# Row-maxima DMA moved from the Activation queue to the Sync queue as one transfer, stack filling split per operand, and the prologue and task schedule reordered

A Trainium2 kernel in raw Bass, reviewed for correctness before it was run.

## The reference

~~~python
import numpy as np
import jax
import jax.numpy as jnp
def _softmax(x, axis=-1):
    return jax.nn.softmax(x, axis=axis)
def _gelu(x):
    return jax.nn.gelu(x, approximate=True)
def _silu(x):
    return jax.nn.silu(x)
def _sigmoid(x):
    return jax.nn.sigmoid(x)
def _layernorm(x, axis=-1, eps=1e-05):
    m = jnp.mean(x, axis=axis, keepdims=True)
    v = jnp.var(x, axis=axis, keepdims=True)
    return (x - m) / jnp.sqrt(v + eps)
def _scatter_add(tgt, idx, src, axis=0):
    return tgt.at[idx].add(src)
def _segment_sum(src, seg, n):
    return jax.ops.segment_sum(src, seg, n)
kernel_name = 'mk_xattn_seq_d1_seqx_r4_4a12cb'
def setup_inputs(seed: int=0):
    np.random.seed(seed)
    _w = jnp.asarray
    def _rec_inputs():
        import jax
        import jax.numpy as jnp
        _rk = jax.random.key(seed)
        x = -0.000296 + 1 * jax.random.normal(jax.random.fold_in(_rk, 1), (4, 512, 320), jnp.float32)
        _lenS = 512 - jax.random.randint(jax.random.fold_in(_rk, 7), (4,), 0, max(1, 512 // 4) + 1, jnp.int32)
        _lenS2 = 512 - jax.random.randint(jax.random.fold_in(_rk, 8), (4,), 0, max(1, 512 // 4) + 1, jnp.int32)
        _ctx_2048P = jax.random.normal(jax.random.fold_in(_rk, 11), (4, 16, 512), jnp.float32)
        _ctx_2048c = jax.random.dirichlet(jax.random.fold_in(_rk, 511), 0.3 * jnp.ones((16,), jnp.float32), (4, 512))
        _ctx_2048t = jnp.einsum('bsk,bkd->bsd', _ctx_2048c, _ctx_2048P)
        _ctx_2048t = _ctx_2048t * jax.lax.rsqrt(jnp.mean(jnp.square(_ctx_2048t)) + 1e-12) * 0.953939
        ctx_2048 = 0.00118529 + 0.99962 * (_ctx_2048t + 0.3 * jax.random.normal(jax.random.fold_in(_rk, 611), (4, 512, 512), jnp.float32))
        fside_Bx4x4_0 = jax.random.uniform(jax.random.fold_in(_rk, 12), (4, 4, 4), jnp.float32, 0.0, 0.981965)
        return (x, ctx_2048, fside_Bx4x4_0)
    x, ctx_2048, fside_Bx4x4_0 = _rec_inputs()
    def _L0_xattn_setup():
        import jax, jax.numpy as jnp
        import numpy as np
        HEADS = 20
        NUM_IP_TOKENS = 4
        NUM_DUMMY_TOKENS = 4
        IP_SCALE = 1.0
        ASPECT_RATIO = 1.0
        NEG = -10000.0
        def _grid_hw(seq_len, aspect_ratio):
            width = int((seq_len / aspect_ratio) ** 0.5)
            height = seq_len // width
            while width * height != seq_len:
                if width * height < seq_len:
                    width += 1
                else:
                    width -= 1
                height = seq_len // width
            return (height, width)
        def _sdpa(q, k, v, mask=None):
            dh = q.shape[-1]
            scores = jnp.einsum('bhqd,bhkd->bhqk', q, k) / jnp.sqrt(jnp.asarray(dh, q.dtype))
            if mask is not None:
                scores = scores + mask
            probs = jax.nn.softmax(scores, axis=-1)
            return jnp.einsum('bhqk,bhkd->bhqd', probs, v)
        def _split_heads(x, heads):
            b, l, d = x.shape
            return x.reshape(b, l, heads, d // heads).transpose(0, 2, 1, 3)
        def _merge_heads(x):
            b, h, l, dh = x.shape
            return x.transpose(0, 2, 1, 3).reshape(b, l, h * dh)
        def _ip_mask(bbox, batch_size, seq_len, dtype):
            M = bbox.shape[1]
            height, width = _grid_hw(seq_len, ASPECT_RATIO)
            x = jnp.linspace(0.0, 1.0, width, dtype=dtype)
            y = jnp.linspace(0.0, 1.0, height, dtype=dtype)
            yg, xg = jnp.meshgrid(y, x, indexing='ij')
            xg = xg.reshape(-1)
            yg = yg.reshape(-1)
            x1, y1, x2, y2 = (bbox[..., 0:1], bbox[..., 1:2], bbox[..., 2:3], bbox[..., 3:4])
            inside = (xg >= x1) & (xg <= x2) & (yg >= y1) & (yg <= y2)
            ip_mask = jnp.where(inside, 0.0, NEG).astype(dtype)
            ip_mask = jnp.transpose(ip_mask, (0, 2, 1))[:, None]
            ip_mask = jnp.repeat(ip_mask, NUM_IP_TOKENS // M, axis=-1)
            dummy = jnp.where(jnp.any(inside, axis=1), NEG, 0.0).astype(dtype)
            dummy = jnp.repeat(dummy[:, None, :, None], NUM_DUMMY_TOKENS, axis=-1)
            return jnp.concatenate([dummy, ip_mask], axis=-1)
        key = jax.random.key(seed)
        ks = jax.random.split(key, 12)
        B, S, D, C = (4, 1024, 320, 512)
        text_len, M = (77, 4)
        hidden_states = jax.random.normal(ks[0], (B, S, D), jnp.float32)
        encoder_hidden_states = jax.random.normal(ks[1], (B, text_len + NUM_IP_TOKENS + NUM_DUMMY_TOKENS, C), jnp.float32)
        p1 = jax.random.uniform(ks[2], (B, M, 2), jnp.float32)
        p2 = jax.random.uniform(ks[3], (B, M, 2), jnp.float32)
        bbox = jnp.concatenate([jnp.minimum(p1, p2), jnp.maximum(p1, p2)], axis=-1)
        s = 0.02
        w_q = jax.random.normal(ks[4], (D, D), jnp.float32) * s
        w_k = jax.random.normal(ks[5], (C, D), jnp.float32) * s
        w_v = jax.random.normal(ks[6], (C, D), jnp.float32) * s
        w_k_ip = jax.random.normal(ks[7], (C, D), jnp.float32) * s
        w_v_ip = jax.random.normal(ks[8], (C, D), jnp.float32) * s
        w_out = jax.random.normal(ks[9], (D, D), jnp.float32) * s
        b_out = jnp.zeros((D,), jnp.float32)
        return {'hidden_states': hidden_states, 'encoder_hidden_states': encoder_hidden_states, 'bbox': bbox, 'w_q': w_q, 'w_k': w_k, 'w_v': w_v, 'w_k_ip': w_k_ip, 'w_v_ip': w_v_ip, 'w_out': w_out, 'b_out': b_out}
    _L0_xattn_all = _L0_xattn_setup()
    _L0_xattn_in = {k: v for k, v in _L0_xattn_all.items() if k in ('w_q', 'w_k', 'w_v', 'w_k_ip', 'w_v_ip', 'w_out', 'b_out')}
    del _L0_xattn_all
    return {'x': x, 'ctx_2048': ctx_2048, 'fside_Bx4x4_0': fside_Bx4x4_0, 'L0_xattn_w_q': _L0_xattn_in['w_q'], 'L0_xattn_w_k': _L0_xattn_in['w_k'], 'L0_xattn_w_v': _L0_xattn_in['w_v'], 'L0_xattn_w_k_ip': _L0_xattn_in['w_k_ip'], 'L0_xattn_w_v_ip': _L0_xattn_in['w_v_ip'], 'L0_xattn_w_out': _L0_xattn_in['w_out'], 'L0_xattn_b_out': _L0_xattn_in['b_out']}
def reference(x, ctx_2048, fside_Bx4x4_0, L0_xattn_w_q, L0_xattn_w_k, L0_xattn_w_v, L0_xattn_w_k_ip, L0_xattn_w_v_ip, L0_xattn_w_out, L0_xattn_b_out):
    import jax
    import jax.numpy as jnp
    def _L0_xattn_ref(hidden_states, encoder_hidden_states, bbox, w_q, w_k, w_v, w_k_ip, w_v_ip, w_out, b_out):
        import jax, jax.numpy as jnp
        import numpy as np
        HEADS = 20
        NUM_IP_TOKENS = 4
        NUM_DUMMY_TOKENS = 4
        IP_SCALE = 1.0
        ASPECT_RATIO = 1.0
        NEG = -10000.0
        def _grid_hw(seq_len, aspect_ratio):
            width = int((seq_len / aspect_ratio) ** 0.5)
            height = seq_len // width
            while width * height != seq_len:
                if width * height < seq_len:
                    width += 1
                else:
                    width -= 1
                height = seq_len // width
            return (height, width)
        def _sdpa(q, k, v, mask=None):
            dh = q.shape[-1]
            scores = jnp.einsum('bhqd,bhkd->bhqk', q, k) / jnp.sqrt(jnp.asarray(dh, q.dtype))
            if mask is not None:
                scores = scores + mask
            probs = jax.nn.softmax(scores, axis=-1)
            return jnp.einsum('bhqk,bhkd->bhqd', probs, v)
        def _split_heads(x, heads):
            b, l, d = x.shape
            return x.reshape(b, l, heads, d // heads).transpose(0, 2, 1, 3)
        def _merge_heads(x):
            b, h, l, dh = x.shape
            return x.transpose(0, 2, 1, 3).reshape(b, l, h * dh)
        def _ip_mask(bbox, batch_size, seq_len, dtype):
            M = bbox.shape[1]
            height, width = _grid_hw(seq_len, ASPECT_RATIO)
            x = jnp.linspace(0.0, 1.0, width, dtype=dtype)
            y = jnp.linspace(0.0, 1.0, height, dtype=dtype)
            yg, xg = jnp.meshgrid(y, x, indexing='ij')
            xg = xg.reshape(-1)
            yg = yg.reshape(-1)
            x1, y1, x2, y2 = (bbox[..., 0:1], bbox[..., 1:2], bbox[..., 2:3], bbox[..., 3:4])
            inside = (xg >= x1) & (xg <= x2) & (yg >= y1) & (yg <= y2)
            ip_mask = jnp.where(inside, 0.0, NEG).astype(dtype)
            ip_mask = jnp.transpose(ip_mask, (0, 2, 1))[:, None]
            ip_mask = jnp.repeat(ip_mask, NUM_IP_TOKENS // M, axis=-1)
            dummy = jnp.where(jnp.any(inside, axis=1), NEG, 0.0).astype(dtype)
            dummy = jnp.repeat(dummy[:, None, :, None], NUM_DUMMY_TOKENS, axis=-1)
            return jnp.concatenate([dummy, ip_mask], axis=-1)
        B, S, D = hidden_states.shape
        residual = hidden_states
        end_pos = encoder_hidden_states.shape[1] - (NUM_IP_TOKENS + NUM_DUMMY_TOKENS)
        text = encoder_hidden_states[:, :end_pos]
        ip_h = encoder_hidden_states[:, end_pos:]
        q = _split_heads(hidden_states @ w_q, HEADS)
        k = _split_heads(text @ w_k, HEADS)
        v = _split_heads(text @ w_v, HEADS)
        out_text = _sdpa(q, k, v)
        out_text = _merge_heads(out_text)
        mask_ip = _ip_mask(bbox, B, S, hidden_states.dtype)
        k_ip = _split_heads(ip_h @ w_k_ip, HEADS)
        v_ip = _split_heads(ip_h @ w_v_ip, HEADS)
        out_ip = _merge_heads(_sdpa(q, k_ip, v_ip, mask=mask_ip))
        out = out_text + IP_SCALE * out_ip
        out = out @ w_out + b_out
        out = out + residual
        return out
    x = _L0_xattn_ref(x, ctx_2048, fside_Bx4x4_0, L0_xattn_w_q, L0_xattn_w_k, L0_xattn_w_v, L0_xattn_w_k_ip, L0_xattn_w_v_ip, L0_xattn_w_out, L0_xattn_b_out)
    return x
_drawn_inputs = setup_inputs
def setup_inputs(seed=0):
    import zlib
    import numpy as np
    out = dict(_drawn_inputs(seed))
    spreads = {'L0_xattn_b_out': (0.0, 0.1)}
    factors = {'L0_xattn_w_q': 6.026, 'L0_xattn_w_k': 8.0, 'L0_xattn_w_k_ip': 6.802}
    for name, (base, spread) in spreads.items():
        noise = np.random.default_rng([zlib.crc32(name.encode()), seed]).standard_normal(out[name].shape)
        drawn = base * np.exp(spread * noise) if base else spread * noise
        out[name] = jnp.asarray(drawn.astype(out[name].dtype))
    for name, factor in factors.items():
        out[name] = (out[name] * factor).astype(out[name].dtype)
    return out
~~~

## The kernel before

This version passed the check below.

Parts that the change does not touch are left out, as marked.

~~~python
import concourse.bass as bass
from concourse import mybir
from contextlib import ExitStack
def cross_attention_kernel(
    nc: bass.Bass,
    x: bass.AP,
    x_t: bass.AP,
    ctx_t: bass.AP,
    ctx_ip_t: bass.AP,
    bbox: bass.AP,
    w_q: bass.AP,
    w_k: bass.AP,
    w_v: bass.AP,
    w_k_ip: bass.AP,
    w_v_ip: bass.AP,
    w_out: bass.AP,
    b_out: bass.AP,
    grid: bass.AP,
    eye: bass.AP,
    out: bass.AP,
):
    fp32 = mybir.dt.float32
    bf16 = mybir.dt.bfloat16
    ALU = mybir.AluOpType
    ACT = mybir.ActivationFunctionType
    AX = mybir.AxisListType
    B, S, D = x.shape
    C = ctx_t.shape[1]
    H, DH, NIP = 20, D // 20, 8
    T = ctx_t.shape[2] - NIP
    NEG = -10000.0
    GH = 4
    NG = H // GH
    NT = 4
    QT, KT = S // NT, T // NT
    HT = 128 // DH
    NC = C // 128
    TILES = [(t, min(128, D - 128 * t)) for t in range((D + 127) // 128)]
    ND = len(TILES)
    PAIRS = [(0, 0), (1, 0), (2, 0), (0, 1), (1, 1), (0, 2), (1, 2)]
    SR = DH * len(PAIRS)
    STEPS, SLOTS = NG * NT, GH
    UNITS = STEPS * SLOTS
    LEAD = 6
    SCALE = float(DH) ** -0.5
    PLAN = {
        (0, 3): ("q", 0), (1, 1): ("pt", 0), (1, 3): ("k", 0), (2, 1): ("mt", 1), (2, 3): ("ips", 1),
        (3, 1): ("q", 1), (4, 1): ("pt", 1), (4, 3): ("k", 1), (5, 1): ("oip", 0), (6, 1): ("mt", 2),
        (6, 3): ("ips", 2), (7, 1): ("qk", 2), (7, 3): ("oip", 1), (8, 2): ("oip", 2),
        (9, 1): ("v", 0), (10, 1): ("mt", 3), (10, 2): ("f", 0), (10, 3): ("ips", 3),
        (11, 1): ("v", 1), (12, 2): ("f", 1), (13, 1): ("v", 2), (14, 1): ("mt", 4),
        (14, 3): ("ips", 4), (15, 1): ("v", 3), (16, 1): ("f", 2), (18, 1): ("mt", 0),
        (18, 3): ("ips", 0), (19, 3): ("f", 3),
    }
    FIRST = {(0, 1): ("kip", 0), (3, 3): ("vip", 0), (5, 1): ("ips_first", 0)}
    NEXT = ("q", "k", "qk", "v")
    LAST = ("pt", "oip", "f")
    PROLOGUE = ([("q", 0), ("k", 0), ("q", 1), ("k", 1), ("qk", 2)] + [("v", i) for i in range(NT)]
                + [("mt", 0)])
    EPILOGUE = ([("pt", 0), ("pt", 1)] + [("oip", i) for i in range(ND)]
                + [("f", i) for i in range(NT)])
    PROJ = [("q", 0), ("k", 0), ("q", 1), ("k", 1), ("qk", 2)]
    NP = len(PROJ)
    PROJ_OF = [(0, 1), (2, 3), (4,)]
    def plan(has_last, has_next):
        def kept(task):
            if task[0] in NEXT or task in (("mt", 0), ("ips", 0)):
                return has_next
            return has_last or task[0] not in LAST
        kept_tasks = {at: task for at, task in PLAN.items() if kept(task)}
        if not has_last:
            kept_tasks.update(FIRST)
            kept_tasks[5, 3] = kept_tasks.pop((2, 3))
        return kept_tasks
    def batch_of(task, b):
        if task[0] in NEXT or task in (("mt", 0), ("ips", 0)):
            return b + 1
        return b - 1 if task[0] in LAST else b
    class Turns:
        def __init__(self, tasks, half, odd):
            self.place = {task: n for n, task in enumerate(tasks)}
            self.half, self.odd, self.count = half, odd, len(tasks)
        def has(self, task):
            return task in self.place
        def bank(self, task):
            return (self.place[task] + self.odd) % 2
        def uses(self, task):
            return self.half + (self.place[task] + self.odd) // 2
        def done(self, task):
            return self.half * 2 + self.odd + self.place[task] + 1
    N0 = len(PROLOGUE)
    N1 = len(plan(False, True))
    NB = len(PLAN)
# ... lines 94 to 99 left out
    PRO = Turns(PROLOGUE, 0, 0)
    before_end = N0 + N1 + (B - 2) * NB + len(plan(True, False))
    EPI = Turns(EPILOGUE, before_end // 2, before_end % 2)
    ctx = ExitStack()
    with ctx:
        def sb(name, shape, dt=fp32):
            return ctx.enter_context(nc.sbuf_tensor(name, shape, dt))
        def pb(name):
            return ctx.enter_context(nc.psum_tensor(name, [128, 512], fp32))
        def sem(name):
            return ctx.enter_context(nc.semaphore(name))
# ... lines 111 to 129 left out
        P = sb("P", [KT, 2, GH, S])
# ... lines 131 to 154 left out
        parts_d = nc.dram_tensor("parts_scratch", [NP, 3, 128, S], bf16, kind="Internal").ap()
        kip_d = nc.dram_tensor("kip_scratch", [3, D, B * NIP], bf16, kind="Internal").ap()
        vip_d = nc.dram_tensor("vip_scratch", [B * NIP, D], fp32, kind="Internal").ap()
        den_d = nc.dram_tensor("den_scratch", [NG, GH, S], fp32, kind="Internal").ap()
        og_d = nc.dram_tensor("og_scratch", [NG, GH, 2, DH, S], fp32, kind="Internal").ap()
# ... lines 160 to 194 left out
        def _(sp):
            def load_x(b):
                for t, rows in TILES:
                    sp.dma_start(xT[0:rows, t, :], x_t[b, 128 * t:128 * t + rows]).then_inc(x_in, 16)
            def load_ctx(b):
                sp.dma_start(cT[:, :, :], ctx_t[b].rearrange("(c p) n -> p c n", p=128)).then_inc(c_in, 16)
            def store_parts(i, b):
                sp.wait_ge(parts_made, NP * b + i + 1)
                if not (isinstance(b, int) and b == 0):
                    sp.wait_ge(stacked[i // 2], 16 * 2 * len(PAIRS) * b)
                sp.dma_start(parts_d[i].rearrange("i r s -> r i s"), parts[:, i]).then_inc(parts_out[i], 16)
            def fill_stacks(t, b, units_done):
                for i in PROJ_OF[t]:
                    sp.wait_ge(parts_out[i], 16 * (b + 1))
                if units_done is None:
                    sp.wait_ge(zeroed_p, 2)
                else:
                    sp.wait_ge(st_done, units_done)
                rows = TILES[t][1]
                for kind, stack, width in ((0, qst, S), (1, kst, T)):
                    tile, r = (2 * t + kind, 0) if rows == 128 else (NP - 1, kind * rows)
                    for slot, pair in enumerate(PAIRS):
                        sp.dma_start(
                            stack[slot * DH:(slot + 1) * DH, t * HT:t * HT + rows // DH, :],
                            parts_d[tile, pair[kind], r:r + rows, 0:width].rearrange("(h d) s -> d h s", d=DH),
                        ).then_inc(stacked[t], 16)
            def place_output(b, g, tn=None):
                n = NG * b + g
                sp.wait_ge(og_made, n + 1)
                read = ("oip", g // 2)
                if g % 2 == 0 and tn is not None and tn.has(read):
                    sp.wait_ge(work_free[tn.bank(read)], tn.uses(read) + 1)
                sp.dma_start(og_d[g].rearrange("j c d s -> (j c d) s"), og[:, g % 2]).then_inc(og_out, 16)
                sp.wait_ge(og_out, 16 * (n + 1))
                t, r = g // 2, (g % 2) * GH * DH
                sp.dma_start(denc[:, g % 2, :], og_d[g, :, 1, 0].rearrange("j (r w) -> j r w", r=128 // GH)).then_inc(den_in, 16)
                sp.dma_start(num[r:r + GH * DH, t, :], og_d[g, :, 0]).then_inc(placed[t], 16)
            def spread_den(b, g):
                n = NG * b + g
# ... lines 234 to 237 left out
                sp.dma_start(den[r:r + GH * DH, t, :],
                             den_d[g].unsqueeze(1).broadcast_to([GH, DH, S])).then_inc(placed[t], 16)
            def load_residual(b):
                sp.dma_start(xres[:, :, :], x[b].rearrange("(n p) d -> p n d", p=QT)).then_inc(xres_in, 16)
            def store_output(b, i, tn):
                sp.wait_ge(work_free[tn.bank(("f", i))], tn.uses(("f", i)) + 1)
                sp.dma_start(out[b, i * QT:(i + 1) * QT], ob[:, i]).then_inc(stored, 16)
            def store_image_prompt(tn):
                sp.wait_ge(kip_parts, 1)
                for t, rows in TILES:
                    sp.dma_start(kip_d[:, 128 * t:128 * t + rows].rearrange("i r m -> r i m"),
                                 kipp[0:rows, :, t]).then_inc(kip_out, 16)
                sp.wait_ge(kip_out, 16 * ND)
                for slot, pair in enumerate(PAIRS):
                    sp.dma_start(kipst[slot * DH:(slot + 1) * DH, :, :],
                                 kip_d[pair[1]].rearrange("(h d) m -> d h m", d=DH)).then_inc(kip_in, 16)
                sp.wait_ge(work_free[tn.bank(("vip", 0))], tn.uses(("vip", 0)) + 1)
                sp.dma_start(vip_d, vips[:, :]).then_inc(vip_out, 16)
            def lay_blocks():
                sp.wait_ge(vip_out, 16)
                sp.wait_ge(zeroed_p, 3)
                for h in range(H):
                    t, r = h // HT, h % (2 * HT) * NIP
                    sp.dma_start(vblocks[r:r + NIP, :, t, h % HT * DH:(h % HT + 1) * DH],
                                 vip_d.rearrange("(b k) c -> k b c", k=NIP)[:, :, h * DH:(h + 1) * DH]).then_inc(vblocks_in, 16)
            def iteration(b, has_last, has_next):
                tn = turns(b, has_last, has_next)
                for s in range(STEPS):
                    if s == 0 and has_last:
                        place_output(b - 1, NG - 1)
                    if s == 1 and has_last:
                        fill_stacks(2, b, UNITS * b)
                    if s == 2 and has_last:
                        spread_den(b - 1, NG - 1)
                    if s > 4 and s % 4 == 0:
                        spread_den(b, s // 4 - 2)
                    if s == 1 and not has_last:
                        store_image_prompt(tn)
# ... lines 276 to 294 left out
                        fill_stacks(1, b + 1, UNITS * b + 64)
                        if not (isinstance(b, int) and b == B - 2):
                            sp.wait_ge(work_done, tn.done(("v", NT - 1)))
                            load_ctx(b + 2)
                    if s == STEPS - 1:
                        spread_den(b, NG - 2)
                if has_last:
                    store_output(b - 1, NT - 1, tn)
                load_residual(b)
            load_x(0)
            sp.dma_start(wq[:, 0:2, :], w_q[0:256].rearrange("(t p) d -> p t d", p=128)).then_inc(wq_in, 16)
            sp.dma_start(wq[0:TILES[-1][1], ND - 1, :], w_q[256:D]).then_inc(wq_in, 16)
            load_ctx(0)
            sp.dma_start(idf[:, :], eye).then_inc(eye_in, 16)
            for i in range(2):
                store_parts(i, 0)
            sp.dma_start(cipT[:, :, :], ctx_ip_t.rearrange("(c p) m -> p c m", p=128)).then_inc(cip_in, 16)
            fill_stacks(0, 0, None)
            for i in range(2, NP):
                store_parts(i, 0)
            fill_stacks(1, 0, None)
            fill_stacks(2, 0, None)
            sp.wait_ge(work_done, PRO.done(("v", NT - 1)))
            load_x(1)
            load_ctx(1)
            for t, rows in TILES:
                sp.dma_start(wo[0:rows, t, :], w_out[128 * t:128 * t + rows]).then_inc(wo_in, 16)
            sp.dma_start(bias[:, :], b_out.unsqueeze(0).broadcast_to([128, D])).then_inc(bias_in, 16)
            iteration(0, False, True)
            for b in range(1, B - 1):
                iteration(b, True, True)
# ... lines 326 to 331 left out
            for t in range(ND):
                sp.wait_ge(stacked[t], 16 * 2 * len(PAIRS) * B)
        @block.tensor
        def _(pe):
            def taken(task, tn):
                pe.wait_ge(work_free[tn.bank(task)], tn.uses(task) + 1)
            def task(which, b, tn):
                kind, i = which
                bank = work[tn.bank(which)]
                uses = tn.uses(which)
                if not (isinstance(uses, int) and uses == 0):
                    pe.wait_ge(work_free[tn.bank(which)], uses)
                if kind == "q":
                    if i == 0:
                        pe.wait_ge(x_in, 16 * ND * (b + 1))
                    for c in range(ND):
                        last = nc.tensor.matmul(bank[:, :], wq[:, c, 128 * i:128 * (i + 1)],
                                                xT[:, c, :], start=(c == 0), stop=(c == ND - 1))
                elif kind == "k":
                    if i == 0:
                        pe.wait_ge(c_in, 16 * (b + 1))
                    for c in range(NC):
                        last = nc.tensor.matmul(bank[:, :], wk[:, c, 128 * i:128 * (i + 1)],
# ... lines 355 to 366 left out
                elif kind == "mt":
                    pe.wait_ge(m_parts, NG * b + i + 1)
                    last = nc.tensor.transpose(bank[:, :].bitcast(bf16)[0:3 * GH * NT, 0:128], mparts[:, :], idb[:, :])
                elif kind in ("ips", "ips_first"):
                    if kind == "ips_first":
                        pe.wait_ge(kip_in, 16 * len(PAIRS))
                    for n in range(NT):
                        for j in range(GH):
# ... lines 375 to 379 left out
                elif kind == "pt":
                    pe.wait_ge(ip_probs, b + 1)
                    cols = min(128, H * NIP - 128 * i)
                    for n in range(NT):
                        last = nc.tensor.transpose(bank[0:cols, n * QT:(n + 1) * QT],
                                                   ipp[:, n, 128 * i:128 * i + cols], idf[:, :])
                elif kind == "oip":
                    if i == 0:
                        taken(("pt", 0), tn)
                        taken(("pt", 1), tn)
                        pe.wait_ge(vb_made, b + 1)
                    last = nc.tensor.matmul(bank[0:TILES[i][1], :], vb[:, i, 0:TILES[i][1]], pT[:, i // 2, :],
                                            start=True, stop=True)
# ... lines 393 to 399 left out
                elif kind == "kip":
                    pe.wait_ge(cip_in, 16)
                    pe.wait_ge(wip_in, 16)
                    for t, rows in TILES:
                        for c in range(NC):
# ... lines 405 to 407 left out
                elif kind == "vip":
                    pe.wait_ge(wip_in, 32)
                    for c in range(NC):
                        last = nc.tensor.matmul(bank[0:B * NIP, 0:D], cipT[:, c, :], wip[:, c, :],
                                                start=(c == 0), stop=(c == NC - 1))
                last.then_inc(work_done, 1)
            def st(b, s, j):
                g, kt = s // NT, s % NT
                h = g * GH + j
                i = UNITS * b + s * SLOTS + j
                if kt == 0 and j == 0:
                    pe.wait_ge(m_rows, 48 * (NG * b + g + 1))
                if not (isinstance(i, int) and i < 2):
                    pe.wait_ge(exp_done, i - 1)
                nc.tensor.matmul(st_bank[j % 2][0:KT, :], kst[:, h, kt * KT:(kt + 1) * KT], qst[:, h, :],
                                 start=True, stop=True).then_inc(st_done, 1)
            def mx(b, u, j):
                g, n = u // NT, u % NT
                h = g * GH + j
                i = UNITS * b + u * SLOTS + j
                if n == 0 and j == 0 and g % 2 == 0:
                    pe.wait_ge(stacked[g // 2], 16 * 2 * len(PAIRS) * (b + 1))
                if not (isinstance(i, int) and i < 2):
                    pe.wait_ge(mx_read, i - 1)
                nc.tensor.matmul(mx_bank[j % 2][:, 0:T], qst[0:SR, h, n * QT:(n + 1) * QT], kst[0:SR, h, :],
                                 start=True, stop=True).then_inc(mx_done, 1)
            def pv(b, s):
                g, kt = s // NT, s % NT
                if kt == 0:
                    pe.wait_ge(values_made, NG * b + g + 1)
                    earlier = NG * b + g - {0: 1, 1: 3}.get(g, 2)
                    if not (isinstance(earlier, int) and earlier < 0):
                        pe.wait_ge(og_made, earlier + 1)
                pe.wait_ge(exp_done, UNITS * b + (s + 1) * SLOTS)
                for j in range(GH):
                    last = nc.tensor.matmul(pv_bank[g % 2][32 * j:32 * (j + 1), :], vaug[:, kt, g * GH + j, :],
                                            P[:, s % 2, j, :], start=(kt == 0), stop=(kt == NT - 1))
                last.then_inc(pv_done, 1)
            def iteration(b, has_last, has_next):
# ... lines 447 to 460 left out
                            pv(b, s - 1)
                pv(b, STEPS - 1)
            pe.wait_ge(zeroed_v, 4)
            pe.wait_ge(wq_in, 32)
            for which in PROLOGUE:
                if which == ("k", 0):
                    pe.wait_ge(wk_in, 16)
                if which == ("v", 0):
                    pe.wait_ge(wv_in, 16)
                if which[0] == "v" and which[1] >= 2:
                    for u in (2 * which[1] - 4, 2 * which[1] - 3):
                        for j in range(SLOTS):
                            mx(0, u, j)
                if which == ("mt", 0):
                    pe.wait_ge(idb_made, 1)
                task(which, 0, PRO)
            pe.wait_ge(wo_in, 16 * ND)
            for u in range(NT, LEAD):
                for j in range(SLOTS):
                    mx(0, u, j)
            iteration(0, False, True)
            for b in range(1, B - 1):
                iteration(b, True, True)
# ... lines 484 to 487 left out
        def _(act):
            def copy_out(dst, src, which, tn):
                nc.scalar.activation(dst, src, ACT.Copy).then_inc(work_free[tn.bank(which)], 1)
            def task(which, b, tn):
                kind, i = which
                if kind in ("oip", "f"):
                    return
                bank = work[tn.bank(which)]
                act.wait_ge(work_done, tn.done(which))
                if which in PROJ:
                    n = PROJ.index(which)
                    if not (isinstance(b, int) and b == 0):
                        act.wait_ge(parts_out[n], 16 * b)
                    nc.scalar.activation(parts[:, n, 0, :], bank[:, :], ACT.Copy).then_inc(first_part, 1)
                elif kind == "v":
                    if i == 0 and not (isinstance(b, int) and b == 0):
                        act.wait_ge(values_made, NG * b)
                    copy_out(vst[:, i, :], bank[0:KT, 0:D], which, tn)
                elif kind == "mt":
                    n = NG * b + i
                    if not (isinstance(n, int) and n == 0):
                        act.wait_ge(m_rows, 48 * n)
                    copy_out(mT[:, :], bank[:, :].bitcast(bf16)[0:3 * GH * NT, 0:128], which, tn)
                    act.wait_ge(work_free[tn.bank(which)], tn.uses(which) + 1)
                    for k in range(3):
                        act.dma_start(
                            qst[SR + k:SR + k + 1, i * GH:(i + 1) * GH, :].rearrange("o h s -> o (h s)"),
                            mT[k * GH * NT:(k + 1) * GH * NT, :]).then_inc(m_rows, 16)
                elif kind in ("ips", "ips_first"):
                    if not (isinstance(b, int) and b == 0):
                        act.wait_ge(ip_masked, b)
                    nc.scalar.activation(ips[:, :, i * GH * NIP:(i + 1) * GH * NIP],
                                         bank[:, 0:NT * GH * NIP].rearrange("p (n c) -> p n c", n=NT),
                                         ACT.Copy, scale=SCALE).then_inc(work_free[tn.bank(which)], 1)
                elif kind == "pt":
                    cols = min(128, H * NIP - 128 * i)
                    copy_out(pT[0:cols, i, :], bank[0:cols, :], which, tn)
# ... lines 525 to 530 left out
            def exp(b, s, j):
                i = UNITS * b + s * SLOTS + j
                act.wait_ge(st_done, i + 1)
                step = STEPS * b + s
                if j == 0 and not (isinstance(step, int) and step < 2):
                    act.wait_ge(pv_done, step - 1)
                nc.scalar.activation(P[:, s % 2, j, :], st_bank[j % 2][0:KT, :], ACT.Exp,
                                     scale=SCALE).then_inc(exp_done, 1)
            def take_output(b, g):
                n = NG * b + g
                act.wait_ge(pv_done, NT * (n + 1))
                earlier = n - {0: 1, 1: 3}.get(g, 2)
                if not (isinstance(earlier, int) and earlier < 0):
                    act.wait_ge(og_out, 16 * (earlier + 1))
                nc.scalar.activation(og[:, g % 2, :], pv_bank[g % 2][:, :], ACT.Copy).then_inc(og_made, 1)
            def iteration(b, has_last, has_next):
                tn = turns(b, has_last, has_next)
                tasks = plan(has_last, has_next)
                for s in range(STEPS):
                    for j in range(SLOTS):
# ... lines 551 to 555 left out
                            take_output(b, s // NT - 1)
                        if (s, j) == (1, 2) and not has_last:
                            act.wait_ge(work_done, tn.done(("kip", 0)))
                            act.dma_start(wip[:, :, :], w_v_ip.rearrange("(c p) d -> p c d", p=128)).then_inc(wip_in, 16)
                        if (s, j) == (17, 0):
                            act.wait_ge(ip_shifted, b + 1)
                            nc.scalar.activation(ipp[:, :, :], ipp[:, :, :], ACT.Exp).then_inc(ip_exp, 1)
                take_output(b, NG - 1)
            act.dma_start(wk[:, :, :], w_k.rearrange("(c p) d -> p c d", p=128)).then_inc(wk_in, 16)
            act.dma_start(wv[:, :, :], w_v.rearrange("(c p) d -> p c d", p=128)).then_inc(wv_in, 16)
            act.dma_start(boxes[:, :, :, :].rearrange("p b m c -> p (b m c)"),
                          bbox.rearrange("b m c -> (b m c)").unsqueeze(0).broadcast_to([128, B * 16])).then_inc(box_in, 16)
            act.dma_start(gxy[:, :, :], grid.rearrange("(n p) c -> p n c", p=QT)).then_inc(box_in, 16)
            act.dma_start(wip[:, :, :], w_k_ip.rearrange("(c p) d -> p c d", p=128)).then_inc(wip_in, 16)
            for which in PROLOGUE:
                task(which, 0, PRO)
            iteration(0, False, True)
            for b in range(1, B - 1):
                iteration(b, True, True)
            iteration(B - 1, True, False)
            for which in EPILOGUE:
                task(which, B - 1, EPI)
        @block.vector
        def _(dve):
            def task(which, b, tn):
                kind, i = which
                if kind not in ("q", "k", "qk", "oip", "f", "kip"):
# ... lines 583 to 585 left out
                if which in PROJ:
                    p = PROJ.index(which)
                    n = NP * b + p
                    dve.wait_ge(first_part, n + 1)
                    if not (isinstance(n, int) and n < 2):
                        dve.wait_ge(parts_made, n if p == 0 else n - 1)
                    nc.vector.tensor_tensor(resid[:, p % 2, :], bank[:, :], parts[:, p, 0, :],
                                            ALU.subtract).then_inc(free, 1)
                    dve.wait_ge(free, tn.uses(which) + 1)
                    nc.vector.tensor_copy(parts[:, p, 1, :], resid[:, p % 2, :]).then_inc(second_part, 1)
                elif kind == "oip":
                    rows = TILES[i][1]
                    dve.wait_ge(work_done, tn.done(which))
                    dve.wait_ge(normed, ND * b + i + 1)
                    nc.vector.tensor_tensor(oT[0:rows, i, :], bank[0:rows, :], num[0:rows, i, :],
                                            ALU.add).then_inc(free, 1)
                elif kind == "f":
                    dve.wait_ge(work_done, tn.done(which))
                    if i == 0:
                        dve.wait_ge(res_made, b + 1)
                        if not (isinstance(b, int) and b == 0):
                            dve.wait_ge(stored, 16 * NT * b)
                    nc.vector.tensor_tensor(ob[:, i, :], bank[:, 0:D], xres[:, i, :], ALU.add).then_inc(free, 1)
                elif kind == "kip":
                    w = B * NIP
                    dve.wait_ge(kip_first, ND)
                    for t, rows in TILES:
                        nc.vector.tensor_tensor(kipr[0:rows, t], bank[0:rows, t * w:(t + 1) * w],
                                                kipp[0:rows, 0, t], ALU.subtract).then_inc(kip_step, 1)
                    dve.wait_ge(kip_step, ND)
                    for t, rows in TILES:
                        nc.vector.tensor_copy(kipp[0:rows, 1, t], kipr[0:rows, t]).then_inc(kip_step, 1)
                    dve.wait_ge(kip_step, 2 * ND)
                    for t, rows in TILES:
                        last = nc.vector.tensor_tensor(kipp[0:rows, 2, t], kipr[0:rows, t], kipp[0:rows, 1, t], ALU.subtract)
# ... lines 621 to 625 left out
            def row_max(b, u, j):
                n = u % NT
                i = UNITS * b + u * SLOTS + j
                dve.wait_ge(mx_done, i + 1)
                nc.vector.tensor_reduce(mrow[:, j * NT + n:j * NT + n + 1], mx_bank[j % 2][:, 0:T],
                                        axis=AX.X, op=ALU.max).then_inc(mx_read, 1)
            def cut_maxima(b, g):
                n = NG * b + g
                w = GH * NT
                dve.wait_ge(mx_read, UNITS * b + (g + 1) * NT * SLOTS)
                nc.vector.tensor_scalar(mparts[:, 0:w], mrow[:, :], -1.0, None, ALU.mult).then_inc(m_step, 1)
                dve.wait_ge(m_step, 3 * n + 1)
                nc.vector.scalar_tensor_tensor(out=mres[:, :], in0=mrow[:, :], scalar=-1.0, in1=mparts[:, 0:w],
                                               op0=ALU.mult, op1=ALU.subtract).then_inc(m_step, 1)
                dve.wait_ge(m_step, 3 * n + 2)
                nc.vector.tensor_copy(mparts[:, w:2 * w], mres[:, :]).then_inc(m_step, 1)
                dve.wait_ge(m_step, 3 * n + 3)
                nc.vector.tensor_tensor(mparts[:, 2 * w:3 * w], mres[:, :], mparts[:, w:2 * w],
                                        ALU.subtract).then_inc(m_parts, 1)
            def invert_den(b, g):
                dve.wait_ge(den_in, 16 * (NG * b + g + 1))
                nc.vector.reciprocal(denc[:, g % 2, :], denc[:, g % 2, :]).then_inc(den_inv, 1)
            def iteration(b, has_last, has_next):
                tn = turns(b, has_last, has_next)
                tasks = plan(has_last, has_next)
                for s in range(STEPS):
                    for j in range(SLOTS):
# ... lines 653 to 669 left out
                        if (s, j) == (16, 0):
                            dve.wait_ge(ip_masked, b + 1)
                            nc.vector.tensor_reduce(ipmax[:, :], ipp[:, :, :].rearrange("p n (h k) -> p (n h) k", k=NIP),
                                                    axis=AX.X, op=ALU.max).then_inc(ip_max, 1)
                        if (s, j) == (18, 0):
                            dve.wait_ge(ip_exp, b + 1)
                            nc.vector.tensor_reduce(ipden[:, :], ipp[:, :, :].rearrange("p n (h k) -> p (n h) k", k=NIP),
                                                    axis=AX.X, op=ALU.add).then_inc(ip_step, 1)
                            dve.wait_ge(ip_step, b + 1)
                            nc.vector.reciprocal(ipden[:, :], ipden[:, :]).then_inc(ip_inv, 1)
            for padded in (xT, wq, wo, oT):
                nc.vector.memset(padded[TILES[-1][1]:128, ND - 1, :], 0.0).then_inc(zeroed_v, 1)
            for which in PROLOGUE:
                if which[0] == "v" and which[1] >= 2:
                    for u in (2 * which[1] - 4, 2 * which[1] - 3):
                        for j in range(SLOTS):
                            row_max(0, u, j)
                if which == ("v", 0):
                    dve.wait_ge(eye_in, 16)
                    nc.vector.tensor_copy(idb[:, :], idf[:, :]).then_inc(idb_made, 1)
                if which == ("mt", 0):
                    cut_maxima(0, 0)
                task(which, 0, PRO)
            for u in range(NT, LEAD):
                for j in range(SLOTS):
                    row_max(0, u, j)
            dve.wait_ge(box_in, 32)
            for e, (corner, axis, op) in enumerate(((0, 0, ALU.is_ge), (1, 1, ALU.is_ge), (2, 0, ALU.is_le), (3, 1, ALU.is_le))):
                for b in range(B):
                    nc.vector.tensor_tensor(
                        cmp[:, e, 16 * b:16 * (b + 1)].rearrange("p (n m) -> p n m", n=NT),
                        gxy[:, :, axis:axis + 1].broadcast_to([128, NT, 4]),
                        boxes[:, b, :, corner].unsqueeze(1).broadcast_to([128, NT, 4]), op).then_inc(box_step, 1)
            dve.wait_ge(box_step, 4 * B)
            nc.vector.tensor_tensor(cmp[:, 0], cmp[:, 0], cmp[:, 1], ALU.mult).then_inc(box_step, 1)
            nc.vector.tensor_tensor(cmp[:, 2], cmp[:, 2], cmp[:, 3], ALU.mult).then_inc(box_step, 1)
            dve.wait_ge(box_step, 4 * B + 2)
            nc.vector.tensor_tensor(cmp[:, 0], cmp[:, 0], cmp[:, 2], ALU.mult).then_inc(box_step, 1)
            dve.wait_ge(box_step, 4 * B + 3)
            inside = cmp[:, 0].rearrange("p (n m) -> p n m", m=4)
            nc.vector.tensor_reduce(anyin[:, :], inside, axis=AX.X, op=ALU.max).then_inc(box_step, 1)
            mask_rows = mask[:, :, :, :].rearrange("p b n k -> p (b n) k")
            nc.vector.tensor_scalar(mask_rows[:, :, 4:8], inside, 1.0, -NEG, ALU.subtract, ALU.mult).then_inc(mask_made, 1)
            dve.wait_ge(box_step, 4 * B + 4)
            nc.vector.tensor_scalar(mask_rows[:, :, 0:4], anyin[:, :].unsqueeze(2).broadcast_to([128, B * NT, 4]),
                                    NEG, None, ALU.mult).then_inc(mask_made, 1)
            iteration(0, False, True)
            for b in range(1, B - 1):
                iteration(b, True, True)
            iteration(B - 1, True, False)
            invert_den(B - 1, NG - 1)
            for which in EPILOGUE:
                task(which, B - 1, EPI)
        @block.gpsimd
        def _(pool):
            def cut(p, b, tn):
                n = NP * b + p
                pool.wait_ge(second_part, n + 1)
                if not (isinstance(b, int) and b == 0):
                    pool.wait_ge(parts_out[p], 16 * b)
                nc.gpsimd.tensor_tensor(out=parts[:, p, 2, :], in0=resid[:, p % 2, :], in1=parts[:, p, 1, :],
                                        op=ALU.subtract).then_inc(parts_made, 1)
            def lay_values(b, g, tn):
                if g == 0:
                    for i in (NT - 2, NT - 1):
                        pool.wait_ge(work_free[tn.bank(("v", i))], tn.uses(("v", i)) + 1)
                if not (isinstance(b, int) and b == 0):
                    pool.wait_ge(pv_done, STEPS * (b - 1) + NT * (g + 1))
                nc.gpsimd.tensor_copy(
                    vaug[:, :, g * GH:(g + 1) * GH, 0:DH],
                    vst[:, :, g * GH * DH:(g + 1) * GH * DH].rearrange("p n (h d) -> p n h d", d=DH)).then_inc(values_made, 1)
            def normalise(b, t):
                rows = TILES[t][1]
                pool.wait_ge(placed[t], (b + 1) * (64 if t < 2 else 32))
                nc.gpsimd.tensor_tensor(out=num[0:rows, t], in0=num[0:rows, t], in1=den[0:rows, t],
                                        op=ALU.mult).then_inc(normed, 1)
# ... lines 746 to 751 left out
            def mask_scores(b, tn):
                pool.wait_ge(work_free[tn.bank(("ips", 4))], tn.uses(("ips", 4)) + 1)
                if tn.has(("pt", 1)):
                    pool.wait_ge(work_done, tn.done(("pt", 1)))
                for n in range(NT):
                    last = nc.gpsimd.tensor_tensor(
# ... lines 758 to 822 left out
_INS = ['fside_Bx4x4_0', 'L0_xattn_w_q', 'L0_xattn_w_k', 'L0_xattn_w_v',
        'L0_xattn_w_k_ip', 'L0_xattn_w_v_ip', 'L0_xattn_w_out', 'L0_xattn_b_out']
def kernel(**inputs):
# ... lines 826 to 831 left out
    def give(name, a):
        arrays[name] = a
        args.append(nc.dram_tensor(name, a.shape, _mybir.dt.from_np(a.dtype), kind="ExternalInput").ap())
# ... lines 835 to 853 left out
    args.append(nc.dram_tensor("out_0_dram", shape, _mybir.dt.float32, kind="ExternalOutput").ap())
# ... lines 855 to 858 left out
~~~

## The change

The change takes the three small DMAs that place the cut row maxima into `qst` off the Activation engine. The Sync engine now issues one three-row DMA from `put_maxima`, and the `m_rows` counts drop from 48 to 16 per head group. `fill_stacks` is split so that each stack waits only for its own projection tile. The startup is reordered so that the first stacks, the first maxima and the `w_q` load arrive sooner, and the `mt` transposes move one slot later in the plan.

~~~diff
--- before.py
+++ after.py
@@ -43,14 +43,14 @@
     UNITS = STEPS * SLOTS
     LEAD = 6
     SCALE = float(DH) ** -0.5
     PLAN = {
-        (0, 3): ("q", 0), (1, 1): ("pt", 0), (1, 3): ("k", 0), (2, 1): ("mt", 1), (2, 3): ("ips", 1),
-        (3, 1): ("q", 1), (4, 1): ("pt", 1), (4, 3): ("k", 1), (5, 1): ("oip", 0), (6, 1): ("mt", 2),
+        (0, 3): ("q", 0), (1, 1): ("pt", 0), (1, 3): ("k", 0), (2, 2): ("mt", 1), (2, 3): ("ips", 1),
+        (3, 1): ("q", 1), (4, 1): ("pt", 1), (4, 3): ("k", 1), (5, 1): ("oip", 0), (6, 2): ("mt", 2),
         (6, 3): ("ips", 2), (7, 1): ("qk", 2), (7, 3): ("oip", 1), (8, 2): ("oip", 2),
-        (9, 1): ("v", 0), (10, 1): ("mt", 3), (10, 2): ("f", 0), (10, 3): ("ips", 3),
-        (11, 1): ("v", 1), (12, 2): ("f", 1), (13, 1): ("v", 2), (14, 1): ("mt", 4),
-        (14, 3): ("ips", 4), (15, 1): ("v", 3), (16, 1): ("f", 2), (18, 1): ("mt", 0),
+        (9, 1): ("v", 0), (10, 2): ("mt", 3), (10, 1): ("f", 0), (10, 3): ("ips", 3),
+        (11, 1): ("v", 1), (12, 2): ("f", 1), (13, 1): ("v", 2), (14, 2): ("mt", 4),
+        (14, 3): ("ips", 4), (15, 1): ("v", 3), (16, 1): ("f", 2), (18, 2): ("mt", 0),
         (18, 3): ("ips", 0), (19, 3): ("f", 3),
     }
     FIRST = {(0, 1): ("kip", 0), (3, 3): ("vip", 0), (5, 1): ("ips_first", 0)}
     NEXT = ("q", "k", "qk", "v")
@@ -60,9 +60,8 @@
     EPILOGUE = ([("pt", 0), ("pt", 1)] + [("oip", i) for i in range(ND)]
                 + [("f", i) for i in range(NT)])
     PROJ = [("q", 0), ("k", 0), ("q", 1), ("k", 1), ("qk", 2)]
     NP = len(PROJ)
-    PROJ_OF = [(0, 1), (2, 3), (4,)]
     def plan(has_last, has_next):
         def kept(task):
             if task[0] in NEXT or task in (("mt", 0), ("ips", 0)):
                 return has_next
@@ -202,23 +201,30 @@
                 sp.wait_ge(parts_made, NP * b + i + 1)
                 if not (isinstance(b, int) and b == 0):
                     sp.wait_ge(stacked[i // 2], 16 * 2 * len(PAIRS) * b)
                 sp.dma_start(parts_d[i].rearrange("i r s -> r i s"), parts[:, i]).then_inc(parts_out[i], 16)
-            def fill_stacks(t, b, units_done):
-                for i in PROJ_OF[t]:
-                    sp.wait_ge(parts_out[i], 16 * (b + 1))
+            def fill_stack(kind, t, b, units_done):
+                rows = TILES[t][1]
+                tile, r = (2 * t + kind, 0) if rows == 128 else (NP - 1, kind * rows)
+                stack, width = (qst, S) if kind == 0 else (kst, T)
+                sp.wait_ge(parts_out[tile], 16 * (b + 1))
                 if units_done is None:
                     sp.wait_ge(zeroed_p, 2)
                 else:
                     sp.wait_ge(st_done, units_done)
-                rows = TILES[t][1]
-                for kind, stack, width in ((0, qst, S), (1, kst, T)):
-                    tile, r = (2 * t + kind, 0) if rows == 128 else (NP - 1, kind * rows)
-                    for slot, pair in enumerate(PAIRS):
-                        sp.dma_start(
-                            stack[slot * DH:(slot + 1) * DH, t * HT:t * HT + rows // DH, :],
-                            parts_d[tile, pair[kind], r:r + rows, 0:width].rearrange("(h d) s -> d h s", d=DH),
-                        ).then_inc(stacked[t], 16)
+                for slot, pair in enumerate(PAIRS):
+                    sp.dma_start(
+                        stack[slot * DH:(slot + 1) * DH, t * HT:t * HT + rows // DH, :],
+                        parts_d[tile, pair[kind], r:r + rows, 0:width].rearrange("(h d) s -> d h s", d=DH),
+                    ).then_inc(stacked[t], 16)
+            def fill_stacks(t, b, units_done):
+                fill_stack(0, t, b, units_done)
+                fill_stack(1, t, b, units_done)
+            def put_maxima(g, tn):
+                which = ("mt", g)
+                sp.wait_ge(work_free[tn.bank(which)], tn.uses(which) + 1)
+                sp.dma_start(qst[SR:SR + 3, g * GH:(g + 1) * GH, :].rearrange("i h s -> i (h s)"),
+                             mT[:, :]).then_inc(m_rows, 16)
             def place_output(b, g, tn=None):
                 n = NG * b + g
                 sp.wait_ge(og_made, n + 1)
                 read = ("oip", g // 2)
@@ -262,8 +268,10 @@
                                  vip_d.rearrange("(b k) c -> k b c", k=NIP)[:, :, h * DH:(h + 1) * DH]).then_inc(vblocks_in, 16)
             def iteration(b, has_last, has_next):
                 tn = turns(b, has_last, has_next)
                 for s in range(STEPS):
+                    if s % 4 == 2 and tn.has(("mt", (s + 2) // 4 % NG)):
+                        put_maxima((s + 2) // 4 % NG, tn)
                     if s == 0 and has_last:
                         place_output(b - 1, NG - 1)
                     if s == 1 and has_last:
                         fill_stacks(2, b, UNITS * b)
@@ -300,20 +308,23 @@
                         spread_den(b, NG - 2)
                 if has_last:
                     store_output(b - 1, NT - 1, tn)
                 load_residual(b)
-            load_x(0)
             sp.dma_start(wq[:, 0:2, :], w_q[0:256].rearrange("(t p) d -> p t d", p=128)).then_inc(wq_in, 16)
             sp.dma_start(wq[0:TILES[-1][1], ND - 1, :], w_q[256:D]).then_inc(wq_in, 16)
+            load_x(0)
             load_ctx(0)
             sp.dma_start(idf[:, :], eye).then_inc(eye_in, 16)
-            for i in range(2):
+            store_parts(0, 0)
+            fill_stack(0, 0, 0, None)
+            store_parts(1, 0)
+            fill_stack(1, 0, 0, None)
+            for i in range(2, NP):
                 store_parts(i, 0)
             sp.dma_start(cipT[:, :, :], ctx_ip_t.rearrange("(c p) m -> p c m", p=128)).then_inc(cip_in, 16)
-            fill_stacks(0, 0, None)
-            for i in range(2, NP):
-                store_parts(i, 0)
             fill_stacks(1, 0, None)
+            put_maxima(0, PRO)
+            sp.wait_ge(m_rows, 16)
             fill_stacks(2, 0, None)
             sp.wait_ge(work_done, PRO.done(("v", NT - 1)))
             load_x(1)
             load_ctx(1)
@@ -415,9 +426,9 @@
                 g, kt = s // NT, s % NT
                 h = g * GH + j
                 i = UNITS * b + s * SLOTS + j
                 if kt == 0 and j == 0:
-                    pe.wait_ge(m_rows, 48 * (NG * b + g + 1))
+                    pe.wait_ge(m_rows, 16 * (NG * b + g + 1))
                 if not (isinstance(i, int) and i < 2):
                     pe.wait_ge(exp_done, i - 1)
                 nc.tensor.matmul(st_bank[j % 2][0:KT, :], kst[:, h, kt * KT:(kt + 1) * KT], qst[:, h, :],
                                  start=True, stop=True).then_inc(st_done, 1)
@@ -466,13 +477,12 @@
                 if which == ("k", 0):
                     pe.wait_ge(wk_in, 16)
                 if which == ("v", 0):
                     pe.wait_ge(wv_in, 16)
-                if which[0] == "v" and which[1] >= 2:
-                    for u in (2 * which[1] - 4, 2 * which[1] - 3):
+                if which == ("mt", 0):
+                    for u in range(NT):
                         for j in range(SLOTS):
                             mx(0, u, j)
-                if which == ("mt", 0):
                     pe.wait_ge(idb_made, 1)
                 task(which, 0, PRO)
             pe.wait_ge(wo_in, 16 * ND)
             for u in range(NT, LEAD):
@@ -505,15 +515,10 @@
                     copy_out(vst[:, i, :], bank[0:KT, 0:D], which, tn)
                 elif kind == "mt":
                     n = NG * b + i
                     if not (isinstance(n, int) and n == 0):
-                        act.wait_ge(m_rows, 48 * n)
+                        act.wait_ge(m_rows, 16 * n)
                     copy_out(mT[:, :], bank[:, :].bitcast(bf16)[0:3 * GH * NT, 0:128], which, tn)
-                    act.wait_ge(work_free[tn.bank(which)], tn.uses(which) + 1)
-                    for k in range(3):
-                        act.dma_start(
-                            qst[SR + k:SR + k + 1, i * GH:(i + 1) * GH, :].rearrange("o h s -> o (h s)"),
-                            mT[k * GH * NT:(k + 1) * GH * NT, :]).then_inc(m_rows, 16)
                 elif kind in ("ips", "ips_first"):
                     if not (isinstance(b, int) and b == 0):
                         act.wait_ge(ip_masked, b)
                     nc.scalar.activation(ips[:, :, i * GH * NIP:(i + 1) * GH * NIP],
@@ -561,12 +566,13 @@
                             act.wait_ge(ip_shifted, b + 1)
                             nc.scalar.activation(ipp[:, :, :], ipp[:, :, :], ACT.Exp).then_inc(ip_exp, 1)
                 take_output(b, NG - 1)
             act.dma_start(wk[:, :, :], w_k.rearrange("(c p) d -> p c d", p=128)).then_inc(wk_in, 16)
-            act.dma_start(wv[:, :, :], w_v.rearrange("(c p) d -> p c d", p=128)).then_inc(wv_in, 16)
             act.dma_start(boxes[:, :, :, :].rearrange("p b m c -> p (b m c)"),
                           bbox.rearrange("b m c -> (b m c)").unsqueeze(0).broadcast_to([128, B * 16])).then_inc(box_in, 16)
             act.dma_start(gxy[:, :, :], grid.rearrange("(n p) c -> p n c", p=QT)).then_inc(box_in, 16)
+            act.wait_ge(c_in, 16)
+            act.dma_start(wv[:, :, :], w_v.rearrange("(c p) d -> p c d", p=128)).then_inc(wv_in, 16)
             act.dma_start(wip[:, :, :], w_k_ip.rearrange("(c p) d -> p c d", p=128)).then_inc(wip_in, 16)
             for which in PROLOGUE:
                 task(which, 0, PRO)
             iteration(0, False, True)
@@ -678,22 +684,8 @@
                             dve.wait_ge(ip_step, b + 1)
                             nc.vector.reciprocal(ipden[:, :], ipden[:, :]).then_inc(ip_inv, 1)
             for padded in (xT, wq, wo, oT):
                 nc.vector.memset(padded[TILES[-1][1]:128, ND - 1, :], 0.0).then_inc(zeroed_v, 1)
-            for which in PROLOGUE:
-                if which[0] == "v" and which[1] >= 2:
-                    for u in (2 * which[1] - 4, 2 * which[1] - 3):
-                        for j in range(SLOTS):
-                            row_max(0, u, j)
-                if which == ("v", 0):
-                    dve.wait_ge(eye_in, 16)
-                    nc.vector.tensor_copy(idb[:, :], idf[:, :]).then_inc(idb_made, 1)
-                if which == ("mt", 0):
-                    cut_maxima(0, 0)
-                task(which, 0, PRO)
-            for u in range(NT, LEAD):
-                for j in range(SLOTS):
-                    row_max(0, u, j)
             dve.wait_ge(box_in, 32)
             for e, (corner, axis, op) in enumerate(((0, 0, ALU.is_ge), (1, 1, ALU.is_ge), (2, 0, ALU.is_le), (3, 1, ALU.is_le))):
                 for b in range(B):
                     nc.vector.tensor_tensor(
@@ -712,8 +704,21 @@
             nc.vector.tensor_scalar(mask_rows[:, :, 4:8], inside, 1.0, -NEG, ALU.subtract, ALU.mult).then_inc(mask_made, 1)
             dve.wait_ge(box_step, 4 * B + 4)
             nc.vector.tensor_scalar(mask_rows[:, :, 0:4], anyin[:, :].unsqueeze(2).broadcast_to([128, B * NT, 4]),
                                     NEG, None, ALU.mult).then_inc(mask_made, 1)
+            for which in PROLOGUE:
+                if which == ("v", 0):
+                    dve.wait_ge(eye_in, 16)
+                    nc.vector.tensor_copy(idb[:, :], idf[:, :]).then_inc(idb_made, 1)
+                if which == ("mt", 0):
+                    for u in range(NT):
+                        for j in range(SLOTS):
+                            row_max(0, u, j)
+                    cut_maxima(0, 0)
+                task(which, 0, PRO)
+            for u in range(NT, LEAD):
+                for j in range(SLOTS):
+                    row_max(0, u, j)
             iteration(0, False, True)
             for b in range(1, B - 1):
                 iteration(b, True, True)
             iteration(B - 1, True, False)
~~~

## The check

The check is the build for the chip, then a run in the instruction-level simulator with its race detector on. The run must end, and the outputs must be finite and agree with the reference within bounds. The ways it can end:

A. it passes
B. a data race: two accesses to the same memory (SBUF, PSUM or DRAM) that nothing orders, a PSUM bank conflict among them
C. a semaphore race: a wait that different increments can meet, or an increment or clear that is not ordered with a wait and can change what the wait sees
D. deadlock or hang: instructions wait on each other for ever, whether the build finds the cycle, the simulator stops, or the run times out
E. NaN or inf turns up in an output or on the way
F. wrong values: finite, but they differ from the reference by more than the check allows
G. a read of memory that was never written or still holds another tile's data, or an access out of bounds
H. the build refuses the kernel: no space, an operand or instruction that the hardware rules do not allow, or a check of the builder such as low-precision accumulation
I. the chip stops the program with an error

## The review, before the run

**Riskiest: Sync is in order, and PE now depends on it.** `st` stops at each group start on `m_rows`, which only `put_maxima` raises. Any Sync wait ahead of a `put_maxima` must therefore be satisfiable before PE reaches that group.

- Iteration 0, s=1: `store_image_prompt` waits for `("vip", 0)`, planned at (3, 3), and `put_maxima(1)` sits behind it at s=2. PE first needs those rows at `st(0, 4, 0)`. The vip matmul needs `wip_in` 32, raised by Activation after kip, and a work bank last used by mt 1. Activation's mt 1 wait is `m_rows >= 16`, met in the prologue. There is no cycle, with one slot to spare.
- s=0 and s=1 with `has_last`: `og_made` of the last group and `st_done >= UNITS * b` both belong to the previous iteration.
- `fill_stacks(1, b + 1, UNITS * b + 64)` needs groups 0 to 3, hence `put_maxima(3)` at s=10. The v3 wait beside it is planned at (15, 1), which suggests a place well after s=10.
- `fill_stacks(0, b + 1, …)` must come before Sync's s=14, because PE runs `mx(b + 1, 0, 0)` before mt 4 at (14, 2). Its line is hidden.
- `place_output(b, g)` must not sit behind a `put_maxima` whose cut follows `invert_den` on Vector. The spacing of `spread_den` suggests s=4g+6, which is safe.

**Prologue.** Sync stores part 0, fills q, stores part 1 and fills k, so `stacked[0]` reaches 14·16 = 224. PE runs v0 to v3, `mx` for u=0..3, then mt 0. Vector runs the five projections, `row_max` for the same four units, then the cut. The orders match, and `mx_read` reaches the required 16. `put_maxima(0, PRO)` has place 9, so bank 1, uses 4, wait 5; places 1, 3, 5, 7 and 9 give five increments. PE issues mt 0 before its `wo_in` wait, so Sync can go on to load `wo`.

**`m_rows` counts.** Each group adds 16. PE waits `16 * (NG * b + g + 1)` and Activation waits `16 * n` before rewriting `mT`. That wait keeps two of these DMAs from being in flight together and protects `mT` from overwrite. The last iteration lacks ("mt", 0), and `tn.has` skips it.

**`qst` rows 112 to 114.** The old batch's `st` reads precede the transpose on PE. The chain then runs `work_done`, Activation copy, `work_free`, Sync wait, DMA. Stack fills touch rows 0 to 111 only. The zeroing is covered by the earlier `zeroed_p` wait on Sync.

**Layout of the single DMA.** `mT` row k·16 + j·4 + n maps to flat offset k·2048 + j·512 + n·128 in `i (h s)`, which is exact. Unequal shapes with equal element counts were already used, as [1, 2048] from [16, 128] and `denc` from a three-dimensional source. The Trainium skill's DMA page warns about later dimensions that step partitions, but the passing kernel already relied on such regrouping.

**`fill_stack`.** Tiles 0/1, 2/3 and 4/4 match `PROJ`, with the `kind * rows` offset kept for the last tile. Both halves keep the `st_done` wait. `PROJ_OF` has no remaining visible use.

**Task order.** f 0 now precedes mt 3, still after oip 2 at (8, 2). `Turns` must take sorted slots, because `FIRST` was already appended to the dictionary out of order. Moving mt to slot 2 only gives the Vector cut more time.

**Activation's `c_in` wait.** `load_ctx(1)` follows v3, which follows `wv_in`, which follows this wait. No other increment can meet it. The box DMAs are issued earlier, so Vector's moved mask work cannot block.

**Numerics.** The same values take the same cuts, and no new memory is read unwritten.

The place that deserves the least trust is Sync's hidden schedule around s=5 to s=17, where an unlucky wait would close a cycle.

A 0.78, B 0.05, C 0.03, D 0.08, E 0.01, F 0.02, G 0.01, H 0.02, I 0.00

Forecast: A

## The result

The version passed the check.

## Which parts matter

Each of these was run through the same check:

- the change without its part at lines 509 to 565 (from `act.wait_ge(m_rows, 48 * n)`) of the kernel before: failed with a data race ("RaceCondition: Single-core race (core 0) / WRITE(wv) without proper synchronization with prior op WRITE(wv) that updates wv_in to 16, but this WRITE only waited on wv_in >= 0. Both are SDMA packets (numbered per (queue, engine) ring, over the whole run, in the order their producers registered them): prior is packets on HWDGE queue of Activation (qActDynamicHW) engines 0,1,2,3,4,5,6,7,8,9,10,11,12,13,14,15 (#1 on engine 0); current is packets on HWDGE queue of Activation (qActDynamicHW) engines 0,1,2,3,4,5,6,7,8,9,10,11,12,13,14,15 (#4 on engine 0): same ")
- the change without its part at lines 569 to 716 (from `act.dma_start(wip[:, :, :], w_k_ip.rearrange("(c p) d -> p c d", p=128`) of the kernel before: deadlocked ("DeadlockException: Deadlock detected! / simulate(): machine quiescent with 29 timeline(s) still parked — deadlock: /   core 0 I-107: parked on SemWait { wait: SyncWait { sync_type: semaphore, id: 117, ant_name: Some("work_free1"), wait_mode: sem_ge_imm, wait_value: Some(5), wait_reg: None }, receive_overhead_ns: 0 }")

## Why

**What the two partial runs show.** Both concern the single load of `wv`, which the change deletes in one part and adds back in another.

The part at lines 509 to 565 deletes the early `act.dma_start(wv[:, :, :], ...)`. It also removes Activation's three maxima DMAs and its count of 48, about which the message says nothing. Without that part, both loads exist. The race detector reported two writes of `wv` on the Activation queue, #1 and #4, the later having "only waited on wv_in >= 0". Counting from zero in code order (`wk`, `wv`, `boxes`, `gxy`, `wv`) gives those numbers.

The part from line 569 adds the load back behind `act.wait_ge(c_in, 16)`. Without it, no visible line raises `wv_in`. In PE's prologue order, `pe.wait_ge(wv_in, 16)` stands before `("v", 0)`, and `("mt", 0)` comes four tasks later. Sync reaches `put_maxima(0, PRO)` after its stores and four `fill_stack` calls. `("mt", 0)` has place 9, so bank 1 and 4 earlier uses, and Sync waits for `work_free1` at 5. That equals the parked wait in the message. Sync waits for Activation's copy of `mt` 0, Activation waits for PE, first for `v` 0, and PE waits on `wv_in` for ever. The message names no engine, so matching the wait to Sync is a deduction from the value.

The whole change loads `wv` once. The new `c_in` wait is safe because `load_ctx(0)` on Sync depends on nothing. The next increment of `c_in` comes only after `PRO.done(("v", NT - 1))`, which itself needs `wv`.

**`m_rows`.** One DMA per group adds 16. The prologue issues one. The condition `s % 4 == 2` selects groups 1, 2, 3, 4 and 0 at s = 2, 6, 10, 14 and 18. With B = 4 this gives 1 + 3·5 + 4 = 20 DMAs, and the last wait in `st` is 16·20. In the last batch, `tn.has` drops `("mt", 0)`. One reader left at 48 would have waited for a count that comes too late or never (not run).

**`mT` and `qst` rows 112 to 114.** The DMA waits for `work_free` of the `mt` bank, which Activation's copy raises. The next copy waits `act.wait_ge(m_rows, 16 * n)`, so `mT` is not overwritten in flight. The old maxima have been read by PE before the transpose that feeds the new ones. Without the `work_free` wait nothing visible would order the prologue's DMA after the copy. Without Activation's wait, PE's own `m_rows` wait in `st`, which appears to precede the next transpose, may still order the next copy (neither was run).

**Layout.** `mT` row k·16 + j·4 + n lands at k·2048 + j·512 + n·128, which is the order of the three `qst` rows.

**Split stacks.** `fill_stack` waits `parts_out[tile]` for its own tile and keeps the `st_done` wait. Each `stacked[t]` still collects 14·16 = 224, the full count `mx` waits for. A wait on only one half could be met by increments from any of the fourteen DMAs (not run).

**Plan order.** `f` 0 now runs before `mt` 3, although the dictionary lists `mt` first. `FIRST` was already appended out of order in a version that passed, so bank turns evidently do not follow insertion order. The code of `turns` is left out.

**Not settled.** No run isolates the move of the maxima to Sync, the split or the plan edits. The Vector reorder shares a part with the `wv` load. By reading, the old Vector order would still match PE, but the partial run that kept it deadlocked before it could show this. Much of Sync's per-batch schedule is left out; only the passing run shows that no cycle closes there.

## On a chip

The simulator pass does not show that the single DMA from a [48, 128] source into three `qst` rows lands the same way on silicon. The Trainium skill's DMA page says the partition comes from dim 0 alone, and by the code both sides of this DMA keep partitions in dim 0; no chip run is shown. Whether the start-up becomes faster rests on nothing shown.

## The review in hindsight

The forecast was right. Its prologue count was exact: "`put_maxima(0, PRO)` has place 9, so bank 1, uses 4, wait 5". The value 5 on `work_free1` is the one the deadlocked partial run printed. The count of 16 per group on `m_rows`, traced through both PE and Activation, was right as well.

One step was thin. "Moving mt to slot 2 only gives the Vector cut more time" looks at the producer of `mparts` only. A later transpose also holds `mparts` longer against the next `cut_maxima`, which overwrites it. That cut waits on `mx_read` for all sixteen matmuls of its group, and the last of them seems to follow the transpose by some steps in PE order, judging by `LEAD = 6`. The review did not check this.

## What to carry to other kernels

When a load moves from one place to another, check that exactly one copy remains: in the partial runs the duplicate gave a race between two DMAs on one queue, and the missing one gave a deadlock. A deadlock message may name a wait far from the cause, so follow each engine's code order back to a semaphore that nothing raises. When a DMA moves to another issuing engine, recount its semaphore over all batches and at every waiter, and check every wait that now stands ahead of it in that engine's order.
